# A change to a kernel

A Trainium2 kernel in raw Bass. Each change is traced through the code before it is run; then its result is given, and at the end why.

## The inputs

From the reference program:

~~~python
kernel_name = 'mk_conv_seq_d2_conv_nchw96_2a3662'
~~~

The reference program's inputs, by name, type and shape:

~~~text
x: float32 [32, 96, 56, 56]
L0_conv_conv_w: float32 [96, 1, 7, 7]
L0_conv_conv_b: float32 [96]
L0_conv_ln_g: float32 [96]
L0_conv_ln_b: float32 [96]
L0_conv_w1: float32 [96, 384]
L0_conv_b1: float32 [384]
L0_conv_w2: float32 [384, 96]
L0_conv_b2: float32 [96]
L0_conv_layer_scale: float32 [96, 1, 1]
L1_conv_gamma: float32 [96]
L1_conv_beta: float32 [96]
L1_conv_alpha: float32 []
L1_conv_ln1_g: float32 [96]
L1_conv_ln1_b: float32 [96]
L1_conv_in_proj_w: float32 [96, 384]
L1_conv_conv_w: float32 [192, 1, 3, 3]
L1_conv_conv_b: float32 [192]
L1_conv_x_proj_w: float32 [4, 38, 192]
L1_conv_dt_w: float32 [4, 192, 6]
L1_conv_dt_b: float32 [4, 192]
L1_conv_A_logs: float32 [768, 16]
L1_conv_Ds: float32 [768]
L1_conv_outnorm_g: float32 [192]
L1_conv_outnorm_b: float32 [192]
L1_conv_out_proj_w: float32 [192, 96]
~~~

## The kernel

This version passes the check below. Parts that the changes do not touch are left out, as marked.

~~~python
from contextlib import ExitStack
import concourse.bass as bass
from concourse import mybir
F32 = mybir.dt.float32
F32R = mybir.dt.float32r
ALU = mybir.AluOpType
ACT = mybir.ActivationFunctionType
C = 96
H = W = 56
PIX = H * W
ROWS = 8
RT = ROWS * W
NR = H // ROWS
STEPS = 2 * NR
# ... lines 15 to 17 left out
HALF = TAPS // 2
# ... lines 19 to 22 left out
CS = 8
WPX = CS * CS
NWX = W // CS
WPI = (H // CS) * NWX
TW = 8
TOK = TW * WPX
DN = 2 * C
NS = 16
# ... lines 31 to 57 stand in the diff
    return ap.rearrange("p (w i j) -> p w i j", i=CS, j=CS)
def turned(ap):
    return ap.rearrange("p (w i j) -> p w j i", i=CS, j=CS)
def layer0(nc, x, conv_w, conv_b, ln_g, ln_b, w1, b1, w2, b2, layer_scale, gamma, beta, alpha, act_d, base_d):
    NB = x.shape[0]
    ctx = ExitStack()
    with ctx:
        def sb(name, shape, dt=F32):
            return ctx.enter_context(nc.sbuf_tensor(name, shape, dt))
        def ps(name, shape):
            return ctx.enter_context(nc.psum_tensor(name, shape, F32))
        def sem(name):
            return ctx.enter_context(nc.semaphore(name))
# ... lines 71 to 76 left out
        sq = sb("sq", [C, RT])
# ... lines 78 to 85 left out
        scale = sb("scale", [C, 2, 2])
# ... lines 87 to 106 left out
        consts = sem("consts")
# ... lines 108 to 136 left out
        with nc.Block() as block:
# ... lines 138 to 140 left out
                def load(b, par):
                    one = pixels[bass.ds(b, 1)].rearrange("a c f -> (a c) f")
                    for cb in range(3):
                        for s in range(PROWS):
                            top = (HALF - s) * W
                            sp.dma_start(shifted[32 * s:32 * s + 32, par, cb, top:top + PIX],
                                         one[32 * cb:32 * cb + 32, :]).then_inc(img_in[par], 16)
                    sp.dma_start(image[:, par, :], one).then_inc(img_in[par], 16)
# ... lines 149 to 324 left out
            def _(dve):
# ... lines 326 to 443 left out
                        body(i)
# ... lines 445 to 471 stand in the diff
    with ctx:
        def sb(name, shape, dt=F32):
            return ctx.enter_context(nc.sbuf_tensor(name, shape, dt))
        def ps(name, shape):
            return ctx.enter_context(nc.psum_tensor(name, shape, F32))
# ... lines 477 to 483 stand in the diff
        xp_l = sb("xp_l", [128, 2, NJ, 128])
# ... lines 485 to 487 left out
        mean_y = sb("mean_y", [128, 128])
# ... lines 489 to 497 left out
        skip_l = sb("skip_l", [JB, NJ, JB])
# ... lines 499 to 503 left out
        eps1 = sb("eps1", [128, 1])
# ... lines 505 to 516 stand in the diff
        sp_r = sb("sp_r", [128, TOK])
        sp_a = sb("sp_a", [128, TOK])
# ... lines 519 to 534 stand in the diff
        pp = ps("pp", [128, TOK])
        wl, consts, a_exp_done, a_built, wfold, wbias, wbiased = [
            sem(n + "_1") for n in "wl consts a_exp_done a_built wfold wbias wbiased".split()]
        pp_ready, pp_read = sem("pp_ready"), sem("pp_read")
        (act_in, ln_done, rs_done, shifts, u_done, z_done) = [
            sem(n + "_1") for n in "act_in ln_done rs_done shifts u_done z_done".split()]
        (sp_exp, sp_ln, sp_act, sp_prod, sp_min, dl_done, hd_done, reset_done) = [
# ... lines 542 to 556 stand in the diff
        def has(t):
            return 0 <= t < NT if isinstance(t, int) else True
        def uses_before(b, name):
            at = [n for n, _ in PP].index(name)
            ahead = sum(off == 1 for _, off in PP)
# ... lines 562 to 572 left out
        def tile_of(b, name):
            return b + dict(PP)[name]
        def turned_by(T, f, j):
# ... lines 576 to 585 stand in the diff
            due = []
            for first, f, j in CHAINS:
                T = b + 1 - f - (first + lag) // STEPS1
# ... lines 589 to 593 left out
        with nc.Block() as block:
            @block.sync
            def _(sp):
                loads = []
                def load(dst, src):
                    loads.append(sp.dma_start(dst, src).then_inc(wl, 16))
                sp.wait_ge(consts, 2)
                load(in_l, in_w)
                load(lng[:, 0:1], ln_g.rearrange("(c a) -> c a", a=1))
# ... lines 603 to 611 stand in the diff
                    load(dsk[:], Ds.rearrange("(k j c) -> c k j", c=JB, j=NJ))
                    for part, (rows, first) in enumerate(PARTS):
                        its = slice(first, first + rows)
# ... lines 615 to 618 left out
                    for f in range(2):
                        for h in range(2):
                            k = f + 2 * h
                            top = JB * h
# ... lines 623 to 660 left out
                def shift_rows(b):
                    sp.wait_ge(pp_read, uses_before(b, "xin1") + 1)
                    for dy in range(3):
                        a, c = max(0, 1 - dy), CS - max(0, dy - 1)
                        for r in range(3):
                            src = xi[32 * r:32 * r + 32, :, :].rearrange("p m (w x) -> p (m w) x", x=WPX)
                            dst = xs[32 * dy:32 * dy + 32, 2 * r:2 * r + 2, :].rearrange("p m (w x) -> p (m w) x", x=WPX)
                            sp.dma_start(dst[:, :, a * CS:c * CS],
                                         src[:, :, (a + dy - 1) * CS:(c + dy - 1) * CS]).then_inc(shifts, 16)
# ... lines 670 to 726 stand in the diff
                        else:
# ... lines 728 to 738 stand in the diff
                with sp.Fori(1, NT - 2, 1) as b:
# ... lines 740 to 745 left out
            def _(pool):
                def fill_diag(dst, base, pattern, fill=1.0):
                    return nc.gpsimd.affine_select(out=dst, in_=dst, compare_op=ALU.not_equal, fill=fill, base=base,
                                                   pattern=pattern, channel_multiplier=1)
# ... lines 750 to 758 left out
                fill_diag(ident[:], 0, [[-1, 128]]).then_inc(consts, 1)
                n += 2
                for h in range(2):
                    fill_diag(pick_b[:, NS * h:NS * h + NS], -(JB * h + ROW_B), [[-1, NS]]).then_inc(consts, 1)
                    n += 1
# ... lines 764 to 785 stand in the diff
                    nc.gpsimd.tensor_tensor(sp_y[:], sp_y[:], sp_w[:], ALU.mult).then_inc(sp_prod, 1)
# ... lines 787 to 794 left out
                def times_u(T, f, j):
# ... lines 796 to 803 left out
                    if f == 0:
                        nc.gpsimd.tensor_tensor(dd[:, 1, :], dd[:, 0, :], u[:, j, :], ALU.mult).then_inc(hd_done, 1)
                    else:
                        nc.gpsimd.tensor_tensor(windows(dd[:, 1, :]), windows(dd[:, 0, :]), turned(u[:, j, :]),
                                                ALU.mult).then_inc(hd_done, 1)
                def reset(T, f, j):
# ... lines 810 to 816 stand in the diff
                    pool.wait_ge(z_done, T + 1)
                    nc.gpsimd.tensor_tensor(yf[:], yf[:], z[:], ALU.mult).then_inc(g_done, 1)
# ... lines 819 to 837 left out
            def _(pe):
# ... lines 839 to 841 left out
                for m in range(2):
                    nc.tensor.matmul(pp[0:C, m:m + 1], in_l[:, C * m:C * m + C], lng[:, 1:2], start=True, stop=True)
                for part, (rows, first) in enumerate(PARTS):
                    last = nc.tensor.matmul(pp[0:rows, 2 + part:3 + part], in_l[:, DN + first:DN + first + rows],
# ... lines 846 to 893 stand in the diff
                    before = uses_before(b, name)
                    if not (isinstance(before, int) and before == 0):
                        pe.wait_ge(pp_read, before)
# ... lines 897 to 931 left out
                def steps_of(b, f, j):
                    free_bank(b, f"s{f}{j}")
                    nc.tensor.matmul(pp[:], dt_l[:, f, j, :], xd[:, f, :], start=True, stop=True).then_inc(pp_ready, 1)
# ... lines 935 to 951 stand in the diff
                    for part, (rows, _) in enumerate(PARTS):
                        last = nc.tensor.matmul(pp[:], mean_y[0:rows, :], yf[0:rows, part, :], start=part == 0, stop=part == 1)
                    last.then_inc(pp_ready, 1)
                def y_var(b):
# ... lines 956 to 962 stand in the diff
# ... lines 963 to 968 left out
                def front(b, p):
                    if has(b + 1):
# ... lines 971 to 978 left out
                        if p in S_XD:
                            x_dbl(b, S_XD.index(p))
# ... lines 981 to 994 stand in the diff
                        ahead, f, j = DUT[p]
                        if has(b + ahead):
                            inputs_turned(b, b + ahead, f, j)
                    if p in S_BT:
                        f = S_BT[p]
                        if has(b + 1 - f):
# ... lines 1001 to 1014 stand in the diff
# ... lines 1015 to 1019 left out
            def _(act):
# ... lines 1021 to 1025 left out
                nc.scalar.activation(xbias[:], pp[0:C, 0:2], ACT.Copy).then_inc(wbiased, 1)
                for part, (rows, _) in enumerate(PARTS):
                    nc.scalar.activation(zbias[0:rows, part:part + 1], pp[0:rows, 2 + part:3 + part],
                                         ACT.Copy).then_inc(wbiased, 1)
                act.wait_ge(wbiased, 3)
# ... lines 1031 to 1047 stand in the diff
                    nc.scalar.activation(sq[0:C, :], pp[0:C, :], ACT.Square).then_inc(pp_read, 1)
                def x_scale(b):
                    act.wait_ge(pp_ready, uses_before(b, "var") + 1)
                    nc.scalar.activation(sq[0:C, :], pp[0:C, :], ACT.Ln, bias=eps1[0:C, 0:1]).then_inc(ln_done, 1)
                    act.wait_ge(ln_done, b + 2)
                    nc.scalar.activation(pp[0:C, :], sq[0:C, :], ACT.Exp, scale=-0.5).then_inc(rs_done, 1)
                def x_in(b, m):
                    act.wait_ge(pp_ready, uses_before(b, f"xin{m}") + 1)
                    nc.scalar.activation(xi[0:C, m, :], pp[0:C, :], ACT.Identity, bias=xbias[:, m:m + 1]).then_inc(pp_read, 1)
                def conv_out(b, part):
                    act.wait_ge(pp_ready, uses_before(b, f"cv{part}") + 1)
# ... lines 1059 to 1065 stand in the diff
                        last = nc.scalar.activation(u[JB:128, j, :], rev(pp[rows, :], TOK), ACT.Identity,
                                                    bias=cbias[rows, part:part + 1])
                    last.then_inc(pp_read, 1)
# ... lines 1069 to 1076 left out
                def xd_out(b, f):
# ... lines 1078 to 1080 left out
                    for h in range(2):
                        rows = slice(JB * h, JB * h + JB)
                        src = rev(pp[rows, :], TOK) if h else pp[rows, :]
# ... lines 1084 to 1102 left out
                def logarithms(T, f, j):
# ... lines 1104 to 1108 left out
                    nc.scalar.activation(sp_w[:], sp_w[:], ACT.Exp, scale=-SP_P).then_inc(sp_act, 1)
                def inputs_turned(b, T, f, j):
# ... lines 1111 to 1136 stand in the diff
                    act.wait_ge(yln_done, b)
                    nc.scalar.activation(pp[:], sq[:], ACT.Exp, scale=-0.5).then_inc(yrs_done, 1)
                def y_affine(b, part):
                    rows, _ = PARTS[part]
                    act.wait_ge(pp_read, uses_before(b, "yvar") + 1)
                    nc.scalar.activation(yf[0:rows, part, :], yf[0:rows, part, :], ACT.Identity,
# ... lines 1143 to 1152 stand in the diff
                            logarithms(T, f, j)
                        if p in DUT:
# ... lines 1155 to 1167 stand in the diff
                                y_scale(b)
# ... lines 1169 to 1196 left out
            def _(dve):
                dve.wait_ge(wl, N_WLOADS * 16)
                dve.wait_ge(consts, N_CONSTS)
                nc.vector.tensor_scalar(in_g[:], in_l, lng[:, 0:1], None, ALU.mult)
                nc.vector.tensor_tensor(cw[:], eye3[:].unsqueeze(1).broadcast_to([C, 6 * NJ, 32]),
                                        cw_t[:].rearrange("p b x -> p (b x)").unsqueeze(2).broadcast_to([C, 6 * NJ, 32]),
# ... lines 1203 to 1227 stand in the diff
                    nc.vector.scalar_tensor_tensor(sp_y[:], sp_y[:], SP_LEAST, sp_a[:], ALU.max,
                                                   ALU.min).then_inc(sp_min, 1)
                def normalise(b):
                    dve.wait_ge(rs_done, b + 2)
# ... lines 1232 to 1242 left out
                def output(b):
                    dve.wait_ge(pp_ready, uses_before(b, "yout") + 1)
                    dve.wait_ge(base_in, b * 16)
                    nc.vector.scalar_tensor_tensor(res[:], pp[0:C, :], alp[:, 0:1], res[:], ALU.mult,
# ... lines 1247 to 1256 stand in the diff
                            if p == S_TAKEN:
# ... lines 1258 to 1275 left out
def program(nc, ap, out):
    NB = out.shape[0]
    act_d = nc.dram_tensor("act_d", (C, NB * PIX), F32, kind="Internal").ap()
    base_d = nc.dram_tensor("base_d", (C, NB * PIX), F32, kind="Internal").ap()
# ... lines 1280 to 1286 stand in the diff
    import concourse.bacc as bacc
    from concourse.bass_utils import run_bass_kernel_spmd
    nc = bacc.Bacc("TRN2", target_bir_lowering=False, num_devices=1)
    arrays, ap = {}, {}
    for name, value in inputs.items():
        a = np.ascontiguousarray(value)
        if a.ndim == 0:
# ... lines 1294 to 1299 left out
~~~

## The check

Each version is built for the chip and then run in the instruction-level simulator with its race detector on. The run must end, and the outputs must be finite and agree with the reference within bounds. A version can fail by a data race, a semaphore race, a deadlock, NaN or inf, wrong values, a read of memory that it has not written, or a refusal by the build. The simulator fills memory that was never written with NaN and refuses most reads of bytes that still belong to an earlier tile. The race detector takes semaphore waits and drains, with what follows from them, as order. Queue order serves between TensorE's matmuls and transposes, except in the row-tile case below; on another engine it does not order a compute instruction's write after an earlier compute instruction's read, whatever the distance. It also counts as data races, when nothing orders them, two engines on one PSUM bank and 32-partition quadrant, reads included; two matmuls from different row tiles of one tiling mode into one bank and quadrant; and two Pool instructions in which different Q7 cores both read or both write the same 16 partitions, the cores being counted from each operand's start partition. A wait on an engine's compute instruction covers its earlier compute instructions. Most reads of SBUF or PSUM bytes last written under another tensor's name are refused, padding included.

## Change 1, to the kernel above

~~~diff
--- before.py
+++ after.py
@@ -31,27 +31,29 @@
 RK = 6
 JB = 64
 NJ = DN // JB
-NQ = 2
-MQ = NS // NQ
-STEP = 1024
-SPU = TW * JB * MQ // STEP
-PHASE_J = [0, 0, 1, 2, 1, 2]
-PHASE_H = [0, 1, 0, 0, 1, 1]
-LAST_UNIT = [1, 4, 5]
+JC = 32
+NJC = DN // JC
+NG = 128 // JC
+MG = NS // NG
+WPS = TW // 2
+STEP = WPS * MG * WPX
+TQ = 32
+NE = WPX // TQ
+PHASE_J = [0, 1, 0, 1, 2, 3, 2, 3, 4, 5, 4, 5]
+PHASE_H = [0, 0, 1, 1] * 3
+LAST_STEP = [18, 22]
 UPP = len(PHASE_J)
-SPP = UPP * SPU
+SPP = 2 * UPP
 UNITS = 2 * UPP
 STEPS1 = 2 * SPP
-LAST_OF_H = [3, 5]
+INPUTS = 2 * NE * NG
 LNEPS = 1e-5
 ROOT_RESET = 2.0 ** 45
 A_LEAST = 1e-20
 SP_B, SP_P = 5 / 6, 0.6
 SP_SHIFT = 2.0 ** -21
 SP_LEAST = 2.0 ** -80
-NSLOT = 3
-TQ = 32
-CALLS = 8
+NSLOT = 6
 def rev(ap, n):
     return ap[:, n - 1::-1]
 def windows(ap):
@@ -445,27 +447,24 @@
                 body(NB // 2 - 1, last=True)
                 finish(NB // 2 - 1, 1)
 ROW_ONE, ROW_B, ROW_C = RK, 16, 32
-N_WLOADS = 4 + 2 + 3 + 1 + 4 * 2 + 2 * 2 * NJ * 5
-N_CONSTS = 33
+N_WLOADS = 4 + 4 + 3 + 1 + 4 * 2 + 2 * 2 * NJ * 5
+N_CONSTS = 31 + 128 // TQ
 PARTS = [(2 * JB, 0), (JB, 2 * JB)]
-PP = [("cen", 1), ("yf0", -1), ("s10", 0), ("var", 1), ("d02", 0), ("yf1", -1), ("ymean", -1), ("s11", 0), ("d10", 0),
+PP = [("cen", 1), ("var", 1), ("s10", 0), ("yf1", -1), ("d02", 0), ("ymean", -1), ("s11", 0), ("d10", 0),
       ("xin0", 1), ("xin1", 1), ("yvar", -1), ("s12", 0), ("d11", 0), ("cv0", 1), ("d12", 0), ("cv1", 1),
       ("xd0", 1), ("xd1", 1), ("s00", 1), ("z0", 1), ("z1", 1), ("yout", -1), ("s01", 1), ("d00", 1),
-      ("s02", 1), ("d01", 1)]
-S_CEN, S_VAR, S_NORM = 1, 5, 7
+      ("s02", 1), ("yf0", 0), ("d01", 1)]
+S_CEN, S_VAR, S_NORM = 1, 2, 4
 S_YF, S_YMEAN, S_TAKEN, S_YSQ, S_YVAR, S_SCALED, S_AFFINE, S_GATED, S_YOUT, S_OUT = (
-    [3, 8], 9, 11, 12, 15, 17, [19, 20], 21, 34, 36)
+    {46: (0, 0), 6: (-1, 1)}, 8, 10, 11, 15, 17, [19, 20], 21, 34, 36)
 S_XIN, S_CONV, S_SILU, S_XD, S_Z = [13, 14], [21, 26], 27, [28, 29], [32, 33]
 CHAINS = [(4, 1, 0), (11, 1, 1), (18, 1, 2), (31, 0, 0), (38, 0, 1), (45, 0, 2)]
 DUT = {12: (0, 1, 0), 20: (0, 1, 1), 25: (0, 1, 2), 40: (1, 0, 0), 47: (1, 0, 1), 7: (0, 0, 2)}
 L_LOG, L_PROD, L_MIN, L_U = 1, 2, 5, 5
 S_BT = {8: 1, 32: 0}
-BUILD = {0: (0, 1, 1), 2: (0, 1, 2), 4: (0, 1, 3),
-         12: (1, 0, 0), 14: (1, 0, 1), 17: (1, 0, 2), 18: (1, 0, 3), 21: (1, 1, 0),
-         24: (1, 1, 1), 26: (1, 1, 2), 28: (1, 1, 3),
-         36: (2, 0, 0), 38: (2, 0, 1), 41: (2, 0, 2), 42: (2, 0, 3), 45: (2, 1, 0)}
-S_YE = {14: (0, 0, 0), 26: (0, 0, 1), 30: (0, 0, 2), 38: (0, 1, 0), 2: (-1, 1, 1), 6: (-1, 1, 2)}
-LAG = 6
+BUILD = {18: (0, 0), 19: (0, 2), 20: (0, 1), 21: (0, 3), 22: (1, 0), 23: (1, 2), 24: (1, 1), 25: (1, 3)}
+S_YE = [10, 12, 18, 20, 26, 28]
+AHEAD, LAG = 4, 4
 def layer1(nc, ln_g, ln_b, in_w, conv_w, conv_b, xproj_w, dt_w, dt_b, A_logs, Ds, on_g, on_b, out_w, alpha,
            act_d, base_d, cd, out, NT):
     ctx = ExitStack()
@@ -477,7 +476,7 @@
         def sem(name):
             return ctx.enter_context(nc.semaphore(name))
         ident = sb("ident", [128, 128])
-        mask = sb("mask", [128, JB])
+        mask = sb("mask", [128, JC])
         mask_q = sb("mask_q", [128, TQ])
         pick_b = sb("pick_b", [128, 2 * NS])
         dt_l = sb("dt_l", [128, 2, NJ, 128])
@@ -505,12 +504,13 @@
         ones = sb("ones", [128, 1])
         resets = sb("resets", [128, TW])
         ones_up = sb("ones_up", [128, 1])
-        a_neg = sb("a_neg", [128, 4 * NJ, MQ])
+        a_neg = sb("a_neg", [128, 4 * NJC, MG])
         xa = sb("xa", [C, TOK])
         res = xa
         xc = sb("xc", [C, TOK])
         sq = sb("sq1", [128, TOK])
-        xi = sb("xi", [128, 2, TOK])
+        ye1 = sb("ye1", [128, 4, TOK])
+        xi = ye1[:, 0:2, :]
         xs = sb("xs", [C, 2 * NJ, TOK])
         u = sb("u", [128, NJ, TOK])
         xd = sb("xd", [128, 2, TOK])
@@ -519,16 +519,16 @@
         sp_y = sb("sp_y", [128, TOK])
         sp_w = sb("sp_w", [128, TOK])
         dd = sb("dd", [128, 2, TOK])
-        dl = sb("dl", [128, NJ, 2, TOK])
+        dl = sb("dl", [128, NJC, 2, TOK])
         du_t = sb("du_t", [128, NJ, TOK])
-        dg = sb("dg", [128, 2, SPU, NS * TQ])
-        cc = sb("cc", [128, 2, SPU, STEP])
-        state = sb("state", [128, NSLOT, TW, MQ * WPX])
-        ye0 = sb("ye0", [128, NJ, TOK])
+        dg = sb("dg", [128, 2, 4, NS * TQ])
+        cc = sb("cc", [128, 2, 2, STEP])
+        state = sb("state", [128, NSLOT, TW, MG * WPX])
+        ye0 = sb("ye0", [128, NJC, TOK])
         yf = sb("yf", [128, 2, TOK])
         zi = sb("zi", [128, 2, TOK])
         z = sb("z", [128, 2, TOK])
-        in_l = state[0:C, 0, 0, 0:4 * C]
+        in_l = state[0:C, 0, 0:2, :].rearrange("p w x -> p (w x)")[:, 0:4 * C]
         dbu = [ps(f"dbu{i}", [128, STEP]) for i in range(2)]
         yb = [ps(f"yb{i}", [128, TOK]) for i in range(2)]
         b_t = ps("b_t", [128, TOK])
@@ -542,15 +542,15 @@
             sem(n + "_1") for n in "sp_exp sp_ln sp_act sp_prod sp_min dl_done hd_done reset_done".split()]
         dl_in = [sem(f"dl_in{j}") for j in range(NJ)]
         cd_in = [sem(f"cd_in{f}") for f in range(2)]
-        cc_in = [[sem(f"cc_in{h}{s}") for s in range(SPU)] for h in range(2)]
+        cc_in = [[sem(f"cc_in{h}{s}") for s in range(2)] for h in range(2)]
         (bt_ready, dg_done, dbu_ready, da_done, scan_done, hc_done, ysum_done, ye_done) = [
             sem(n + "_1") for n in "bt_ready dg_done dbu_ready da_done scan_done hc_done ysum_done ye_done".split()]
         (ysq_done, yln_done, yrs_done, yaff_done, g_done, base_in, stored) = [
             sem(n + "_1") for n in "ysq_done yln_done yrs_done yaff_done g_done base_in stored".split()]
         SHIFTS = 9 * 16
-        DUPS = 4 * 16
-        CDS = 4 * 16
-        CCS = 2 * 16
+        DUPS = 4 * NG * 16
+        CDS = 4 * NG * 16
+        CCS = NG * 16
         STORES = TW * 16
         def later(t):
             return not (isinstance(t, int) and t == 0)
@@ -576,10 +576,14 @@
             name = f"d{f}{j}"
             return uses_before(T - dict(PP)[name], name)
         def unit(p):
-            f, of_phase = p // SPP, p % SPP // SPU
-            return f, PHASE_J[of_phase], PHASE_H[of_phase], p // SPU % NSLOT, p % SPU
-        def steps_before(T, f, of_phase):
-            return T * STEPS1 + f * SPP + of_phase * SPU
+            f, of_phase = p // SPP, p % SPP // 2
+            return f, PHASE_J[of_phase], PHASE_H[of_phase], p // 2 % NSLOT, p % 2
+        def block_of(ap, blk):
+            return ap[:, 128 * blk:128 * blk + 128]
+        def halves(ap):
+            return ap.rearrange("p (k x) -> p k x", k=2)
+        def by_place(ap):
+            return ap.rearrange("p (k q t) -> p q k t", k=2, t=WPX)
         def chain(T, f, j):
             return T * (2 * NJ) + f * NJ + j
         def chains_at(b, p, lag):
@@ -603,9 +607,9 @@
                 load(lng[:, 1:2], ln_b.rearrange("(c a) -> c a", a=1))
                 load(alp[:], alpha.partition_broadcast(C))
                 with nc.allow_non_contiguous_dma(reason="small weights, once"):
-                    for q in range(NQ):
-                        load(a_neg[JB * q:JB * q + JB, :, :],
-                             A_logs.rearrange("(g c) n -> c g n", c=JB)[:, :, MQ * q:MQ * q + MQ])
+                    for g in range(NG):
+                        load(a_neg[JC * g:JC * g + JC, :, :],
+                             A_logs.rearrange("(k c) n -> c k n", c=JC)[:, :, MG * g:MG * g + MG])
                     for dy in range(3):
                         load(cw_t[32 * dy:32 * dy + 32, :, :],
                              conv_w[:, 0, dy, :].rearrange("(b c) x -> c b x", c=32))
@@ -670,57 +674,54 @@
                 def both_halves(T, f, j):
                     sp.wait_ge(reset_done, chain(T, f, j) + 1)
                     for h in range(2):
-                        for q in range(NQ):
-                            sp.dma_start(dl[JB * q:JB * q + JB, j, h, :],
-                                         dd[JB * h:JB * h + JB, 0, :]).then_inc(dl_in[j], 16)
+                        for e in range(2):
+                            top = JB * h + JC * e
+                            for g in range(NG):
+                                sp.dma_start(dl[JC * g:JC * g + JC, 2 * j + e, h, :],
+                                             dd[top:top + JC, 0, :]).then_inc(dl_in[j], 16)
                 def c_out(b, f):
                     sp.wait_ge(pp_read, uses_before(b, f"xd{f}") + 1)
                     for h in range(2):
-                        for q in range(NQ):
-                            top = JB * h + ROW_C + MQ * q
-                            sp.dma_start(cd[f, h, q].rearrange("s v m t -> m (s v) t"),
-                                         xd[top:top + MQ, f, :].rearrange("m (w t) -> m w t", t=WPX)
-                                         ).then_inc(cd_in[f], 16)
+                        for g in range(NG):
+                            top = JB * h + ROW_C + MG * g
+                            for k in range(2):
+                                sp.dma_start(cd[f, h, g].rearrange("s (v k) m t -> k m (s v) t", k=2)[k],
+                                             halves(xd[top:top + MG, f, :])[:, k, :].rearrange("m (q t) -> m q t", t=WPX)
+                                             ).then_inc(cd_in[f], 16)
                 def c_rows(T, f, h, s):
                     phase = T * 2 + f
                     if h == 0 and s == 0:
                         sp.wait_ge(cd_in[f], T * CDS + CDS)
                     if later(phase):
-                        sp.wait_ge(hc_done, phase * SPP + (LAST_OF_H[h] * SPU + s + 1 - SPP))
-                    for q in range(NQ):
-                        sp.dma_start(cc[JB * q:JB * q + JB, h, s, :],
-                                     cd[f, h, q, s].rearrange("v m t -> (v m t)").partition_broadcast(JB)
+                        sp.wait_ge(hc_done, phase * SPP + (LAST_STEP[h] + s + 1 - SPP))
+                    for g in range(NG):
+                        sp.dma_start(cc[JC * g:JC * g + JC, h, s, :],
+                                     cd[f, h, g, s].rearrange("w m t -> (w m t)").partition_broadcast(JC)
                                      ).then_inc(cc_in[h][s], 16)
                 def body(b):
                     if has(b):
+                        c_rows(b, 0, 1, 0)
                         c_rows(b, 0, 1, 1)
                     if has(b - 1):
                         load_base(b)
                     if has(b):
-                        c_rows(b, 0, 1, 2)
-                        c_rows(b, 0, 1, 3)
                         both_halves(b, 0, 2)
                         both_halves(b, 1, 0)
-                        c_rows(b, 1, 0, 0)
                     if has(b + 1):
                         shift_rows(b)
                     if has(b):
-                        for s in range(1, SPU):
-                            c_rows(b, 1, 0, s)
                         both_halves(b, 1, 1)
+                        c_rows(b, 1, 0, 0)
+                        c_rows(b, 1, 0, 1)
                         c_rows(b, 1, 1, 0)
+                        both_halves(b, 1, 2)
                         c_rows(b, 1, 1, 1)
-                        both_halves(b, 1, 2)
-                        c_rows(b, 1, 1, 2)
-                        c_rows(b, 1, 1, 3)
                     if has(b + 1):
                         c_out(b, 0)
                     if has(b - 1):
                         store(b)
                     if has(b + 1):
                         both_halves(b + 1, 0, 0)
-                        c_rows(b + 1, 0, 0, 0)
-                        c_rows(b + 1, 0, 0, 1)
                     if has(b + 2):
                         if has(b - 1):
                             sp.wait_ge(stored, b * STORES)
@@ -728,11 +729,10 @@
                             sp.wait_ge(pp_ready, uses_before(b, "cen") + 1)
                         load_act(b + 2)
                     if has(b + 1):
-                        c_rows(b + 1, 0, 0, 2)
-                        c_rows(b + 1, 0, 0, 3)
+                        c_rows(b + 1, 0, 0, 0)
+                        both_halves(b + 1, 0, 1)
+                        c_rows(b + 1, 0, 0, 1)
                         c_out(b, 1)
-                        both_halves(b + 1, 0, 1)
-                        c_rows(b + 1, 0, 1, 0)
                 load_act(0)
                 body(-1)
                 body(0)
@@ -764,22 +764,24 @@
                 for i in range(4):
                     if i:
                         pool.wait_ge(consts, n)
-                    fill_diag(mask_q[:], -TQ * i, [[-1, TQ]]).then_inc(consts, 1)
+                    fill_diag(mask[:], -JC * i, [[-1, JC]]).then_inc(consts, 1)
                     n += 1
+                    if i < WPX * 2 // TQ:
+                        fill_diag(mask_q[:], -TQ * i, [[-1, TQ]]).then_inc(consts, 1)
+                        n += 1
                     if i < 3:
                         fill_diag(eye3[:], -32 * i, [[-1, 32]]).then_inc(consts, 1)
                         n += 1
                     if i < 2:
-                        fill_diag(mask[:], -JB * i, [[-1, JB]]).then_inc(consts, 1)
                         fill_diag(one_row[:], -(JB * i + ROW_ONE), [[0, 1]]).then_inc(consts, 1)
-                        n += 2
+                        n += 1
                 assert n == N_CONSTS
                 def times_c(b, p):
                     f, _, h, slot, s = unit(p)
                     pool.wait_ge(scan_done, b * STEPS1 + p + 1)
-                    if p % SPP < 2 * SPU:
+                    if p % SPP // 2 in (0, 2):
                         pool.wait_ge(cc_in[h][s], (b * 2 + f + 1) * CCS)
-                    its = state[:, slot, 2 * s:2 * s + 2, :].rearrange("p v x -> p (v x)")
+                    its = state[:, slot, WPS * s:WPS * s + WPS, :].rearrange("p w x -> p (w x)")
                     nc.gpsimd.tensor_tensor(its, its, cc[:, h, s, :], ALU.mult).then_inc(hc_done, 1)
                 def product(T, f, j):
                     pool.wait_ge(sp_act, chain(T, f, j) + 1)
@@ -810,7 +812,7 @@
                     phase = T * 2 + f
                     pool.wait_ge(hd_done, chain(T, f, j) + 1)
                     if later(phase):
-                        pool.wait_ge(da_done, phase * (UPP * MQ) + (LAST_UNIT[j] + 1 - UPP) * MQ)
+                        pool.wait_ge(da_done, phase * (UPP * MG) + (4 * j + 4 - UPP) * MG)
                     nc.gpsimd.tensor_tensor(dd[:, 0, 0::WPX], resets[:], resets[:], ALU.mult).then_inc(reset_done, 1)
                 def gate(T):
                     pool.wait_ge(yaff_done, T * 2 + 2)
@@ -846,48 +848,55 @@
                                             lng[:, 1:2], start=True, stop=True)
                 last.then_inc(wbias, 1)
                 pe.wait_ge(wbiased, 3)
-                def inputs(T, p):
-                    f, j, h, _, s = unit(p)
-                    phase = T * 2 + f
-                    if not (isinstance(T, int) and T == 0 and p < 2):
-                        pe.wait_ge(scan_done, T * STEPS1 + p - 1)
-                    if p % SPP < 2 * SPU:
-                        pe.wait_ge(dg_done, phase * (2 * SPU) + h * SPU + s + 1)
-                    if s == 0 and h == 0:
-                        pe.wait_ge(pp_read, turned_by(T, f, j) + 1)
-                    for e in range(2):
-                        if e:
-                            pe.wait_ge(dbu_ready, (T * STEPS1 + p) * CALLS + CALLS // 2)
+                def inputs(T, p, e):
+                    f, J, h, _, s = unit(p)
+                    phase, j = T * 2 + f, J // 2
+                    if e == 0:
+                        if not (isinstance(T, int) and T == 0 and p < 2):
+                            pe.wait_ge(scan_done, T * STEPS1 + p - 1)
+                        if p % SPP // 2 in (0, 2):
+                            pe.wait_ge(dg_done, phase * 8 + 4 * h + 2 * s + 2)
+                        if p % SPP % 8 == 0:
+                            pe.wait_ge(pp_read, turned_by(T, f, j) + 1)
+                    for k in range(2):
                         for v in range(2):
-                            its = slice(TQ * (2 * v + e), TQ * (2 * v + e) + TQ)
-                            for q in range(NQ):
-                                dst = dbu[p % 2][JB * q:JB * q + JB, TOK * v:TOK * v + TOK].rearrange("p (m t) -> p m t", t=WPX)
-                                nc.tensor.matmul(dst[:, :, TQ * e:TQ * e + TQ],
-                                                 du_t[its, j, 128 * s + JB * h:128 * s + JB * h + JB],
-                                                 dg[its, h, s, MQ * TQ * q:MQ * TQ * q + MQ * TQ].rearrange("p (m t) -> p m t", t=TQ),
-                                                 start=True, stop=True).then_inc(dbu_ready, 1)
+                            its = slice(JB * v + TQ * e, JB * v + TQ * e + TQ)
+                            for g in range(NG):
+                                dst = dbu[p % 2][JC * g:JC * g + JC, TOK * v + 256 * k:TOK * v + 256 * k + 256].rearrange(
+                                    "p (m t) -> p m t", t=WPX)
+                                col = 128 * (2 * k + s) + JB * h + JC * (J % 2)
+                                last = nc.tensor.matmul(dst[:, :, TQ * e:TQ * e + TQ], du_t[its, j, col:col + JC],
+                                                        dg[its, h, 2 * k + s, MG * TQ * g:MG * TQ * g + MG * TQ].rearrange(
+                                                            "p (m t) -> p m t", t=TQ), start=True, stop=True)
+                                if k == 1:
+                                    last.then_inc(dbu_ready, 1)
+                def first_halves_written(T, p):
+                    pe.wait_ge(dbu_ready, (T * STEPS1 + p) * INPUTS + INPUTS // NE)
                 def sum_states(T, p):
-                    f, j, h, slot, s = unit(p)
-                    bank = yb[(j + f) % 2]
-                    if s == 0:
-                        pe.wait_ge(hc_done, T * STEPS1 + p + SPU)
-                    if s == 0 and h == 0 and (later(T) or 3 * f + j > 1):
-                        pe.wait_ge(ye_done, T * (2 * NJ) + 3 * f + j - 1)
-                    for m in (2 * s, 2 * s + 1):
-                        src = state[:, slot, :, m * WPX:m * WPX + WPX]
-                        last = nc.tensor.matmul(bank[JB * (m % 2):JB * (m % 2) + JB, :].rearrange("p (w t) -> p w t", t=WPX),
-                                                mask[:], src[:, ::-1, ::-1] if h else src,
-                                                start=h == 0 and m < 2, stop=h == 1 and m >= MQ - 2)
-                        if m == 0 and h == 0 and f == 0:
-                            nc.tensor.matmul(bank[0:JB, :], skip_l[:, j, :], u[0:JB, j, :], start=False, stop=False)
+                    f, J, h, slot, s = unit(p)
+                    bank = yb[J % 2]
+                    pe.wait_ge(hc_done, T * STEPS1 + p + 1)
+                    if s == 0 and h == 0 and (later(T) or 6 * f + J > 1):
+                        pe.wait_ge(ye_done, T * (2 * NJC) + 6 * f + J - 1)
+                    at = 128 * (1 - s if h else s)
+                    for m in range(MG):
+                        src = state[:, slot, WPS * s:WPS * s + WPS, m * WPX:m * WPX + WPX].rearrange(
+                            "p (v k) t -> p k v t", k=2)
+                        dst = halves(bank[JC * m:JC * m + JC, :])[:, :, at:at + 128].rearrange("p k (v t) -> p k v t", t=WPX)
+                        last = nc.tensor.matmul(dst, mask[:], src[:, ::-1, ::-1, ::-1] if h else src,
+                                                start=h == 0 and s == 0, stop=h == 1 and s == 1)
+                    if h == 0 and f == 0:
+                        last = nc.tensor.matmul(halves(bank[0:JC, :])[:, :, at:at + 128],
+                                                skip_l[:, J // 2, JC * (J % 2):JC * (J % 2) + JC],
+                                                halves(u[0:JB, J // 2, :])[:, :, at:at + 128], start=False, stop=False)
                     last.then_inc(ysum_done, 1)
                 def b_columns(T, f):
                     phase = T * 2 + f
                     pe.wait_ge(pp_read, uses_before(T - 1, f"xd{f}") + 1)
                     if later(phase):
-                        pe.wait_ge(dg_done, phase * (2 * SPU))
-                    for s in range(SPU):
-                        last = nc.tensor.matmul(b_t[:, 2 * NS * s:2 * NS * s + 2 * NS], xd[:, f, 128 * s:128 * s + 128],
+                        pe.wait_ge(dg_done, phase * 8)
+                    for blk in range(4):
+                        last = nc.tensor.matmul(b_t[:, 2 * NS * blk:2 * NS * blk + 2 * NS], block_of(xd[:, f, :], blk),
                                                 pick_b[:], start=True, stop=True)
                     last.then_inc(bt_ready, 1)
                 def free_bank(b, name):
@@ -935,17 +944,16 @@
                 def inputs_turned(b, T, f, j):
                     free_bank(b, f"d{f}{j}")
                     pe.wait_ge(hd_done, chain(T, f, j) + 1)
-                    for s in range(SPU):
-                        last = nc.tensor.transpose(pp[:, 128 * s:128 * s + 128], dd[:, 1, 128 * s:128 * s + 128], ident[:])
+                    for blk in range(4):
+                        last = nc.tensor.transpose(pp[:, 128 * blk:128 * blk + 128], block_of(dd[:, 1, :], blk), ident[:])
                     last.then_inc(pp_ready, 1)
-                def y_whole(b, part):
-                    T = b - 1
+                def y_whole(b, T, part):
                     free_bank(b, f"yf{part}")
-                    pe.wait_ge(ye_done, T * (2 * NJ) + 5 + part)
-                    for i, j in enumerate((0, 1) if part == 0 else (2,)):
-                        by_column = xi[:, j, :] if j < 2 else sq[:]
-                        nc.tensor.matmul(pp[JB * i:JB * i + JB, :], mask[:], ye0[:, j, :], start=True, stop=False)
-                        last = nc.tensor.matmul(pp[JB * i:JB * i + JB, :], mask[:], by_column, start=False, stop=True)
+                    pe.wait_ge(ye_done, T * (2 * NJC) + 10 + 2 * part)
+                    for i, J in enumerate((4, 5) if part else (0, 1, 2, 3)):
+                        by_column = ye1[:, J - 2 if part else J, :]
+                        nc.tensor.matmul(pp[JC * i:JC * i + JC, :], mask[:], ye0[:, J, :], start=True, stop=False)
+                        last = nc.tensor.matmul(pp[JC * i:JC * i + JC, :], mask[:], by_column, start=False, stop=True)
                     last.then_inc(pp_ready, 1)
                 def y_mean(b):
                     free_bank(b, "ymean")
@@ -956,7 +964,7 @@
                     free_bank(b, "yvar")
                     pe.wait_ge(ysq_done, b)
                     for part, (rows, _) in enumerate(PARTS):
-                        last = nc.tensor.matmul(pp[:], mean_y[0:rows, :], ye0[0:rows, 1 + part, :], start=part == 0,
+                        last = nc.tensor.matmul(pp[:], mean_y[0:rows, :], ye0[0:rows, 4 + part, :], start=part == 0,
                                                 stop=part == 1)
                     last.then_inc(pp_ready, 1)
                 def y_out(b):
@@ -981,14 +989,16 @@
                         if p in S_Z:
                             gate_in(b, S_Z.index(p))
                     if has(b - 1):
-                        if p in S_YF:
-                            y_whole(b, S_YF.index(p))
                         if p == S_YMEAN:
                             y_mean(b)
                         if p == S_YVAR:
                             y_var(b)
                         if p == S_YOUT:
                             y_out(b)
+                    if p in S_YF:
+                        back, part = S_YF[p]
+                        if has(b + back):
+                            y_whole(b, b + back, part)
                     for _, f, j in chains_at(b, p, 0):
                         steps_of(b, f, j)
                     if p in DUT:
@@ -1001,14 +1011,16 @@
                             b_columns(b + 1 - f, f)
                 def body(b):
                     for p in range(STEPS1):
-                        if p < STEPS1 - 1 and has(b):
-                            inputs(b, p + 1)
-                        if p == STEPS1 - 1 and has(b + 1):
-                            inputs(b + 1, 0)
-                        if p >= LAG and has(b):
-                            sum_states(b, p - LAG)
-                        if p < LAG and has(b - 1):
-                            sum_states(b - 1, p - LAG + STEPS1)
+                        T, q = (b, p + 1) if p < STEPS1 - 1 else (b + 1, 0)
+                        done = b if p >= LAG else b - 1
+                        if has(T):
+                            inputs(T, q, 0)
+                        if has(done):
+                            sum_states(done, (p - LAG) % STEPS1)
+                        elif has(T) and NE > 1:
+                            first_halves_written(T, q)
+                        if has(T) and NE > 1:
+                            inputs(T, q, 1)
                         front(b, p)
                 body(-1)
                 body(0)
@@ -1031,17 +1043,17 @@
                 act.wait_ge(a_built, 1)
                 act.wait_ge(wfold, 2)
                 def decays(T, p):
-                    f, j, h, slot, s = unit(p)
-                    U = p // SPU
-                    if s == 0:
-                        act.wait_ge(dl_in[j], (T * 2 + f + 1) * DUPS)
-                    if later(T) or U >= NSLOT:
-                        act.wait_ge(ysum_done, (T * UNITS + U - NSLOT) * SPU + s + 1)
+                    f, J, h, slot, s = unit(p)
+                    U = p // 2
+                    if p % SPP % 8 == 0:
+                        act.wait_ge(dl_in[J // 2], (T * 2 + f + 1) * DUPS)
+                    if s == 0 and (later(T) or U >= NSLOT):
+                        act.wait_ge(ysum_done, (T * UNITS + U - NSLOT) * 2 + 2)
                     k = f + 2 * h
                     for m in (2 * s, 2 * s + 1):
-                        nc.scalar.activation(state[:, slot, :, m * WPX:m * WPX + WPX],
-                                             dl[:, j, h, :].rearrange("p (w t) -> p w t", t=WPX), ACT.Exp,
-                                             scale=a_neg[:, k * NJ + j, m:m + 1]).then_inc(da_done, 1)
+                        nc.scalar.activation(state[:, slot, :, m * WPX:m * WPX + WPX].rearrange(
+                            "p (q k) t -> p q k t", k=2), by_place(dl[:, J, h, :]), ACT.Exp,
+                                             scale=a_neg[:, k * NJC + J, m:m + 1]).then_inc(da_done, 1)
                 def squares(b):
                     act.wait_ge(pp_ready, uses_before(b, "cen") + 1)
                     nc.scalar.activation(xc[:], pp[0:C, :], ACT.Copy)
@@ -1059,7 +1071,7 @@
                     js = (0, 1) if part == 0 else (2,)
                     if has(b) and later(b + 1):
                         act.wait_ge(hd_done, chain(b, 1, js[-1]) + 1)
-                        act.wait_ge(ysum_done, (b * UNITS + PHASE_J.index(js[-1])) * SPU + 1)
+                        act.wait_ge(ysum_done, (b * UNITS + PHASE_J.index(2 * js[-1] + 1)) * 2 + 2)
                     for i, j in enumerate(js):
                         rows = slice(JB * i, JB * i + JB)
                         nc.scalar.activation(u[0:JB, j, :], pp[rows, :], ACT.Identity, bias=cbias[rows, part:part + 1])
@@ -1111,26 +1123,24 @@
                     phase = T * 2 + f
                     act.wait_ge(pp_ready, uses_before(b, f"d{f}{j}") + 1)
                     if later(phase):
-                        act.wait_ge(dbu_ready, phase * (SPP * CALLS) + (LAST_UNIT[j] + 1 - UPP) * (SPU * CALLS))
+                        act.wait_ge(dbu_ready, phase * (SPP * INPUTS) + (8 * j + 8 - SPP) * INPUTS)
                     nc.scalar.activation(du_t[:, j, :], pp[:], ACT.Copy).then_inc(pp_read, 1)
-                def y_bank(T, f, j):
-                    act.wait_ge(ysum_done, (T * UNITS + UPP * f + LAST_UNIT[j] + 1) * SPU)
-                    if f == 1 and j == 0 and has(T + 1):
+                def y_bank(T, f, J):
+                    act.wait_ge(ysum_done, T * STEPS1 + SPP * f + 2 * (UPP - PHASE_J[::-1].index(J)))
+                    if f == 1 and J == 0 and has(T + 1):
                         act.wait_ge(shifts, (T + 2) * SHIFTS)
                     if f == 0:
-                        nc.scalar.activation(ye0[:, j, :], yb[j % 2][:], ACT.Copy).then_inc(ye_done, 1)
+                        nc.scalar.activation(ye0[:, J, :], yb[J % 2][:], ACT.Copy).then_inc(ye_done, 1)
                     else:
-                        if j == 2 and has(T + 2):
-                            act.wait_ge(rs_done, T + 3)
-                        dst = xi[:, j, :] if j < 2 else sq[:]
-                        nc.scalar.activation(windows(dst), turned(yb[(j + 1) % 2][:]), ACT.Copy).then_inc(ye_done, 1)
+                        nc.scalar.activation(windows(ye1[:, J if J < 4 else J - 2, :]), turned(yb[J % 2][:]),
+                                             ACT.Copy).then_inc(ye_done, 1)
                 def y_whole(b, part):
                     rows, _ = PARTS[part]
                     act.wait_ge(pp_ready, uses_before(b, f"yf{part}") + 1)
                     nc.scalar.activation(yf[0:rows, part, :], pp[0:rows, :], ACT.Copy).then_inc(pp_read, 1)
                 def y_squares(b):
                     act.wait_ge(pp_read, uses_before(b, "ymean") + 1)
-                    nc.scalar.activation(ye0[:, 1:3, :], yf[:], ACT.Square).then_inc(ysq_done, 1)
+                    nc.scalar.activation(ye0[:, 4:6, :], yf[:], ACT.Square).then_inc(ysq_done, 1)
                 def y_scale(b):
                     act.wait_ge(pp_ready, uses_before(b, "yvar") + 1)
                     nc.scalar.activation(sq[:], pp[:], ACT.Ln, bias=eps1[:, 0:1]).then_inc(yln_done, 1)
@@ -1143,10 +1153,10 @@
                                          scale=og[0:rows, part:part + 1], bias=ob[0:rows, part:part + 1]).then_inc(yaff_done, 1)
                 def body(b):
                     for p in range(STEPS1):
-                        if p < STEPS1 - SPU and has(b):
-                            decays(b, p + SPU)
-                        if p >= STEPS1 - SPU and has(b + 1):
-                            decays(b + 1, p + SPU - STEPS1)
+                        if p < STEPS1 - AHEAD and has(b):
+                            decays(b, p + AHEAD)
+                        if p >= STEPS1 - AHEAD and has(b + 1):
+                            decays(b + 1, p + AHEAD - STEPS1)
                         for _, f, j in chains_at(b, p, 0):
                             softplus(b, f, j)
                         for T, f, j in chains_at(b, p, L_LOG):
@@ -1155,13 +1165,16 @@
                             ahead, f, j = DUT[p]
                             if has(b + ahead):
                                 inputs_turned(b, b + ahead, f, j)
-                        if p in S_YE:
-                            back, f, j = S_YE[p]
+                        for f in range(2):
+                            for J, due in enumerate(S_YE):
+                                T = b - (due + SPP * f) // STEPS1
+                                if (due + SPP * f) % STEPS1 == p and has(T):
+                                    y_bank(T, f, J)
+                        if p in S_YF:
+                            back, part = S_YF[p]
                             if has(b + back):
-                                y_bank(b + back, f, j)
+                                y_whole(b, part)
                         if has(b - 1):
-                            if p in S_YF:
-                                y_whole(b, S_YF.index(p))
                             if p == S_YSQ:
                                 y_squares(b)
                             if p == S_YVAR:
@@ -1203,25 +1216,25 @@
                                         ALU.mult)
                 nc.vector.tensor_reduce(dsum[:], dsk[:].rearrange("p k j -> p j k"), mybir.AxisListType.X, ALU.add).then_inc(wfold, 1)
                 dve.wait_ge(wfold, 1)
-                nc.vector.tensor_tensor(skip_l[:], mask[0:JB, :].unsqueeze(1).broadcast_to([JB, NJ, JB]),
+                nc.vector.tensor_tensor(skip_l[:], ident[0:JB, 0:JB].unsqueeze(1).broadcast_to([JB, NJ, JB]),
                                         dsum[:].unsqueeze(2).broadcast_to([JB, NJ, JB]), ALU.mult).then_inc(wfold, 1)
                 dve.wait_ge(a_exp_done, 1)
                 nc.vector.tensor_scalar(a_neg[:], a_neg[:], A_LEAST, -1.0, ALU.max, ALU.mult).then_inc(a_built, 1)
-                def diagonals(T, f, h, s):
+                def diagonals(T, f, h, blk):
                     phase = T * 2 + f
                     dve.wait_ge(bt_ready, phase + 1)
                     if later(phase):
-                        dve.wait_ge(dbu_ready, phase * (SPP * CALLS) + (LAST_OF_H[h] * SPU + s + 1 - SPP) * CALLS)
-                    nc.vector.tensor_tensor(dg[:, h, s, :].rearrange("p (n t) -> p n t", t=TQ),
-                                            b_t[:, 2 * NS * s + NS * h:2 * NS * s + NS * h + NS].unsqueeze(2).broadcast_to(
-                                                [128, NS, TQ]),
+                        dve.wait_ge(dbu_ready, phase * (SPP * INPUTS) + (LAST_STEP[h] + blk % 2 + 1 - SPP) * INPUTS)
+                    col = 2 * NS * blk + NS * h
+                    nc.vector.tensor_tensor(dg[:, h, blk, :].rearrange("p (n t) -> p n t", t=TQ),
+                                            b_t[:, col:col + NS].unsqueeze(2).broadcast_to([128, NS, TQ]),
                                             mask_q[:].unsqueeze(1).broadcast_to([128, NS, TQ]), ALU.mult).then_inc(dg_done, 1)
                 def scan(b, p):
                     _, _, _, slot, s = unit(p)
                     if s == 0:
-                        dve.wait_ge(da_done, (b * UNITS + p // SPU + 1) * MQ)
-                    dve.wait_ge(dbu_ready, (b * STEPS1 + p + 1) * CALLS)
-                    its = state[:, slot, 2 * s:2 * s + 2, :].rearrange("p v x -> p (v x)")
+                        dve.wait_ge(da_done, (b * UNITS + p // 2 + 1) * MG)
+                    dve.wait_ge(dbu_ready, (b * STEPS1 + p + 1) * INPUTS)
+                    its = state[:, slot, WPS * s:WPS * s + WPS, :].rearrange("p w x -> p (w x)")
                     nc.vector.tensor_tensor_scan(its, its, dbu[p % 2][:], 0.0, ALU.mult, ALU.add).then_inc(scan_done, 1)
                 def lesser(T, f, j):
                     dve.wait_ge(sp_prod, chain(T, f, j) + 1)
@@ -1247,10 +1260,13 @@
                                                    ALU.add).then_inc(pp_read, 1)
                 def body(b):
                     for p in range(STEPS1):
-                        if p in BUILD:
-                            ahead, h, s = BUILD[p]
-                            if has(b + ahead // 2):
-                                diagonals(b + ahead // 2, ahead % 2, h, s)
+                        for first, f in ((0, 1), (SPP, 0), (-SPP, 1)):
+                            if p - first in BUILD:
+                                T = b + 1 if first == SPP else b
+                                if first < 0:
+                                    f = 0
+                                if has(T):
+                                    diagonals(T, f, *BUILD[p - first])
                         if has(b + 1) and p == S_NORM:
                             normalise(b)
                         if has(b - 1):
@@ -1280,7 +1296,7 @@
     alpha = ap["L1_conv_alpha"]
     layer0(nc, ap["x"], *[ap["L0_conv_" + n] for n in _L0], ap["L1_conv_gamma"], ap["L1_conv_beta"], alpha,
            act_d, base_d)
-    cd = nc.dram_tensor("cd", (2, 2, NQ, SPU, 2, MQ, WPX), F32, kind="Internal").ap()
+    cd = nc.dram_tensor("cd", (2, 2, NG, 2, WPS, MG, WPX), F32, kind="Internal").ap()
     layer1(nc, *[ap["L1_conv_" + n] for n in _L1], alpha, act_d, base_d, cd, out, NB * PIX // TOK)
 def kernel(**inputs):
     import numpy as np
~~~

### Trace

1. Hunks in order.
- Constants: JC=32, NJC=6, NG=4, MG=4, WPS=4, STEP=1024, TQ=32, NE=2, SPP=24, UNITS=24, STEPS1=48, INPUTS=16, NSLOT=6.
- Schedule: PP order, S_*, BUILD, S_YE, AHEAD=4, LAG=4.
- Buffers: mask [128,32], a_neg, ye1 with xi as a view of it, dl, dg, cc, state, ye0, in_l view. Semaphores: cc_in, DUPS, CDS, CCS.
- SP: a_neg loads, both_halves, c_out, c_rows, body order.
- Pool: mask fills, times_c, reset.
- PE: inputs split by e, first_halves_written, sum_states, b_columns, y_whole, y_var, body.
- ACT: decays, conv_out, inputs_turned, y_bank, y_squares. DVE: skip_l, diagonals, scan, BUILD loop. Program: cd shape.

2. Constants. The four fill rounds now give mask 4, mask_q 4, eye3 3, one_row 2 = 13. They gave 11 when N_CONSTS was 33, so 35 is needed, and 31+128//32 = 35. The a_neg loads go from 2 to 4, and N_WLOADS moves from 4+2 to 4+4. Each refill still sits behind `pool.wait_ge(consts, n)`.

3. Space, in bytes per partition: dl +12K, ye0 +6K, ye1 over xi +4K, cc -16K; state stays 48K, dg and a_neg are unchanged. Net growth is about 6K. The full total needs lines left out; the printed large buffers come to roughly 184K, so nothing printed shows an overflow. in_l takes 384 of the 512 floats in two rows of state slot 0.

4. Window order. decays put window 4k+q at position 2q+k. dbu block 512v+256k of step s is position 4s+2v+k, hence window 4k+2s+v. du_t and dg use block 2k+s and row half v, the same window. c_out places half k, q=(s v), at position (s,v,k): equal. `(s v)` merges because the strides are 1024 and 512. In sum_states, forward columns are 256k+128s+64v. Reversal maps s to 1-s and flips k, v, t, matching `at = 128 * (1 - s if h else s)`. The values agree.

5. State index. n=4g+m in a_neg, in dg columns 128g, and in cd rows ROW_C+4g. The mask sums over g into quadrant m; y_whole sums the quadrants. The skip enters quadrant 0 once per s, only for f=0,h=0. `start` is true only for h=0,s=0 and clears each quadrant's bits across the bank. s=1 therefore overwrites its untouched columns, and h=1 adds. Units alternate J and J+1 on banks 0 and 1, so no other group starts in that bank.

6. Input counts. Increments occur for k=1 only: 2 v × 4 g per e, 16 per step = INPUTS. A wait on those covers the earlier k=0 calls. Step 0 waits dg_done 2 (blocks 0,2), step 1 waits 4, steps 4 and 5 wait 6 and 8, matching the BUILD order. Could BUILD lose entries at the body edge? Keys 18..23 for f=0 fall at p=42..47 with T=b+1, keys 24,25 at p=0,1 with T=b, and f=1 uses p=18..25. All eight arrive. At p=24 diagonals want step 23's inputs, issued by PE at p=22 with scans to 21 needed at most: no cycle.

7. Row tiles. e=0,v=0 uses rows 0..31 and e=1,v=0 rows 32..63, both into bank 0 of dbu and the same quadrants. The old code waited on dbu_ready between them. The new body does `sum_states(...)` or, failing that, `first_halves_written(T, q)`, then `inputs(T, q, 1)`. In body(0), p=0..3 take the explicit wait at 16q+8. From p=4 the only separator is sum_states: its hc_done wait concerns step p-4 and says nothing about these matmuls. Its four `mask[:]` matmuls have K=128, M=32, and cover every row group in a different tiling mode. Each overlaps the rows of both e=0 and e=1, so queue order e=0 → full rows → e=1 is an overlap-by-overlap chain. The Trainium skill's tensor engine page says matmuls start and complete in program order, yet its PSUM page still asks software to synchronise row tiles. It does not state what a full-row matmul between does. This is the one ordering left to inference. Across steps p and p+2, scan_done orders the banks.

8. dl. both_halves issues 2×2×4=16 DMAs, 256 = DUPS. reset waits for units through 4j+3 of the earlier phase, exactly those using J=2j,2j+1. decays wait dl_in at steps 0,8,16: j=0,1,2. du_t is released after step 8j+7, likewise right.

9. C rows. c_out is 16 DMAs, 256=CDS; c_rows is 4, 64=CCS. h=0 last runs in unit 9 (steps 18,19) and h=1 in unit 11 (22,23): LAST_STEP fits. Can c_out(b,1) overwrite cd[1] under a read? It follows c_rows(b+1,0,0,0), which waits for hc step 42, while Pool waited those cc_in values by step 29. cd[0] is guarded through pp_read at p=28, since ACT's decays already waited ysum for steps behind cc_in at 4,5.

10. Slots and banks. decays unit U wait ysum_done 2(U-6)+2, both halves of unit U-6. At ACT p that is sum step p-7, issued at PE p-3. y_bank thresholds are 6,8,14,16,22,24 for J=0..5; the sums finish at PE p=9,11,17,19,25,27, ahead of S_YE. PE waits ye_done 6f+J-1 before reusing a bank. ACT reads and PE writes of one yb bank are thus separated.

11. ye1 reuse. f=1 J=0..3 are written at p=34,36,42,44; yf0 reads at PE p=46 after ye_done 12T+10. J=4,5 reuse entries 2,3 at p=2,4 of the next body. ACT y_whole at 46 waited pp_ready for yf0, so the reads have ended. xi is written at 13,14, later still. J=0 waits shifts (T+2)*144 before covering the DMA's source. y_squares uses ye0 4,5 after yf1's read at 6, and J=4 rewrites it at 26, after ACT waited for yvar.

12. PP order against front: cen1,var2,s10 4,yf1 6,d02 7,ymean 8,s11 11,... yout34,s01 38,d00 40,s02 45,yf0 46,d01 47. It is monotone, so the bank handshakes cannot cross on that count; uses_before is partly left out. conv_out waits for steps 11 and 19, the last skip reads of u for J=3 and J=5.

13. SP order: resets at about 2, 9, shifts 14, 16, hc 18,19,22, reset 23, hc 23, xd0 28, store 36, reset 36, hc 42, reset 43, hc 43. This advances monotonically, and each result is needed later (decays 0 at 44, decays 8 at 4), so no cycle appears.

14. Weighing. Counts, window maps, reuse waits and engine orders all close. The riskiest new access is the e=1 write into dbu without a dbu_ready wait, held apart only by the `mask[:]` matmuls over all 128 rows in sum_states. If that chain does not count as order, the failure is a bank race at body(0), p=4. The full-row overlap makes acceptance more likely, so the forecast is a pass, with a data race as the main alternative.

Verdict before the run: it passes the check (chance of passing: 69 in 100).

### Result

The version failed with a data race.

~~~text
PsumBankConflict: PSUM bank conflict (core 0): PE WRITE(dbu1) and the earlier PE WRITE(dbu1) both use PSUM bank 2, partitions 0-31, and nothing orders them: the earlier instruction is PE instruction #8063 and engine PE is only synchronized with PE instructions through #8038. PSUM collision: two Tensor Engine matmuls from different row tiles (stationary operands at SBUF partitions 0 and 32, tiling mode 32x32) write the same PSUM bank quadrant (partitions 0-31 and 0-31) without ordering. The PE array runs different row tiles of one tiling mode concurrently; on trn2 this is NRT error 1004 (PSUM_COLLISION) at 4 or more fp32 columns per matmul and silently wrong sums at 1-2 columns.
Prior Instruction I-6943 :  PE Matmult out=[dt.float32@dbu1_set+256:[[1024, 32], [64, 4], [1, 32]]] in=[dt.float32@dg_set+3584:[[4096, 32], [1, 128]], dt.float32@du_t_set+448:[[1536, 32], [1, 32]]] start_tensor_calc=True stop_tensor_calc=True tile_size=(32, 32) tile_position=(0, 0)  update:S[dbu_ready_1]++1
Current Instruction I-6957 :  PE Matmult out=[dt.float32@dbu1_set+32:[[1024, 32], [64, 4], [1, 32]]] in=[dt.float32@dg_set+133632:[[4096, 32], [1, 128]], dt.float32@du_t_set+49344:[[1536, 32], [1, 32]]] start_tensor_calc=True stop_tensor_calc=True tile_size=(32, 32) tile_position=(32, 0) 
~~~

## Trying a fix

Step 7 already found this: I-6943 is the `e` = 0 write at `tile_position=(0, 0)`, I-6957 the `e` = 1 write at `(32, 0)`, both into `dbu1`. PE was synchronized only through #8038, before #8063. `elif` skips the wait whenever `sum_states` runs, so it must run on both paths.

~~~diff
--- before.py
+++ after.py
@@ -1018,5 +1018,5 @@
                         if has(done):
                             sum_states(done, (p - LAG) % STEPS1)
-                        elif has(T) and NE > 1:
+                        if has(T) and NE > 1:
                             first_halves_written(T, q)
                         if has(T) and NE > 1:
~~~

Every second half now waits for 16 increments per earlier step plus 8, all from matmuls already queued, so the wait can be met and covers the k=0 calls too. It stands after `sum_states`, adds no increment and uses no space. The two `v` row groups write separate banks and need nothing. The remaining risk is a later fault that this early stop hid, in the reuse of `ye1`, the C rows or the reordered schedule; the recounted waits there appear consistent. Chance of passing: 77 in 100.

The patched version passed the check.

The run confirms that the missing wait was the fault and that nothing hidden behind it fails the check; the patched version was not run on a chip. The patch cures the fault: PE again waits for the first halves before the second on every step. The matmuls of `sum_states` keep their place between the two, so the split of `inputs` by `e` stays. It gives up only the unwaited issue of the second half. No other printed place needs mending.

## Why change 1 failed

The deciding rule is the check's: queue order serves between TensorE's matmuls and transposes, except for "two matmuls from different row tiles of one tiling mode into one bank and quadrant", and only waits and drains, with what follows from them, are order there. Before the change, `if e: pe.wait_ge(dbu_ready, ...)` gave that order on every step.

The Trainium skill's PSUM page makes overlap of such a pair a real error (1004). Whether the full-row `mask[:]` matmuls between the halves prevent it on a chip was not run.

The trace in hindsight. Step 7 reached the exact place, body(0) at p=4, and then excused it: "queue order e=0 → full rows → e=1 is an overlap-by-overlap chain". That chain was assumed. A matmul in between is neither a wait nor a drain. The step leaned on matmuls completing in program order, although it noted itself that the PSUM page leaves row tiles to software.

The printed diff showed the loss: the removed line waited at `(T * STEPS1 + p) * CALLS + CALLS // 2` on every step, while the new wait stands under `elif`, so it vanishes whenever a sum is due.

Step 14 rightly named this write as the riskiest access, but repeated the error by counting the full-row overlap in favour of a pass. Its "engine orders all close" fails for this pair. The counts in steps 2, 6, 8 and 10 hold.

To carry over. When a change removes or makes conditional a wait between matmuls from different row tiles of one tiling mode into one PSUM bank and quadrant, look on every branch for a wait or a drain, or an order that follows from them, that covers the first tile's matmuls. Do not count other matmuls queued between them as that order.
